# A change to a kernel

A Trainium2 kernel in raw Bass. Each change is traced through the code before it is run; then its result is given, and at the end why.

## The inputs

From the reference program:

~~~python
kernel_name = 'mk_conv_attn_hybrid_d4_conv_nchw512_r4_86b449'
~~~

The reference program's inputs, by name, type and shape:

~~~text
x: float32 [16, 128, 32, 32]
L0_conv_conv_w: float32 [128, 8, 3, 3]
L0_conv_bn1_gamma: float32 [128]
L0_conv_bn1_beta: float32 [128]
L0_conv_bn2_gamma: float32 [128]
L0_conv_bn2_beta: float32 [128]
L0_conv_prelu_a: float32 [128]
L1_conv_w_qkv: float32 [384, 128]
L1_conv_w_dw: float32 [384, 1, 5, 5]
L1_conv_w_pw: float32 [48, 8, 8]
L1_conv_w_proj: float32 [128, 256]
L1_conv_bn_gamma: float32 [128]
L1_conv_bn_beta: float32 [128]
L2_attn_wq_s: float32 [128, 128]
L2_attn_wk_s: float32 [128, 128]
L2_attn_wv_r: float32 [128, 32]
L2_attn_wq_r: float32 [128, 128]
L2_attn_wk_ret: float32 [16, 16]
L2_attn_w_out: float32 [128, 128]
L2_ffn_router_w: float32 [11, 128]
L2_ffn_W1: float32 [6, 128, 341]
L2_ffn_b1: float32 [6, 341]
L2_ffn_W2: float32 [6, 341, 128]
L2_ffn_b2: float32 [6, 128]
L3_attn_Wq: float32 [128, 4096]
L3_attn_bq: float32 [4096]
L3_attn_Wk: float32 [128, 1024]
L3_attn_bk: float32 [1024]
L3_attn_Wv: float32 [128, 1024]
L3_attn_bv: float32 [1024]
L3_attn_Wo: float32 [1024, 128]
L3_attn_bo: float32 [128]
L3_ffn_gate_w: float32 [1, 128, 8]
L3_ffn_experts: float32 [8, 128, 128]
~~~

## The kernel

This version passes the check below. Parts that the changes do not touch are left out, as marked.

~~~python
from contextlib import ExitStack
import concourse.bass as bass
from concourse import mybir
F32 = mybir.dt.float32
BF16 = mybir.dt.bfloat16
ALU = mybir.AluOpType
ACT = mybir.ActivationFunctionType
AX = mybir.AxisListType
C = 128
B = 16
HW = 32
N = HW * HW
T = B * N
CH = 512
# ... lines 15 to 17 left out
    def __init__(self, eng, sem, base=0):
        self.eng, self.sem, self.base, self.n = eng, sem, base, 0
# ... lines 20 to 23 left out
class Mem:
# ... lines 25 to 33 left out
    def sb(self, name, shape, dt=F32):
        return self.ctx.enter_context(self.nc.sbuf_tensor(f"{self.tag}_{name}", shape, dt))
    def ps(self, name, shape, dt=F32):
        return self.ctx.enter_context(self.nc.psum_tensor(f"{self.tag}_{name}", shape, dt))
    def sem(self, name):
        self.sems.append(self.nc.alloc_semaphore(f"{self.tag}_{name}"))
        return self.sems[-1]
# ... lines 41 to 44 left out
def block_mask(g, out, k):
    cols = out.shape[1]
    view = out.rearrange("p (b k) -> p b k", k=k)
# ... lines 48 to 54 left out
        s = m.sem("step")
# ... lines 56 to 73 left out
def phase_conv(nc, K, D, X):
    P = HW + 2
    TAPS = 9
    CIN = 8
    NW = CIN * TAPS
    with Mem(nc, "conv") as m:
        Y = m.sb("Y", [C, T])
# ... lines 81 to 92 left out
        acc = [m.ps(f"acc{u}", [C, CH]) for u in range(2)]
# ... lines 94 to 105 left out
        acc_ready, stat_done, acc_saved = m.sem("acc_ready"), m.sem("stat_done"), m.sem("acc_saved")
# ... lines 107 to 117 left out
        with nc.Block() as block:
# ... lines 119 to 169 left out
            def _(v):
# ... lines 171 to 228 left out
                with v.Fori(0, NCH // 2) as i:
                    for h in range(2):
                        v.wait_ge(acc_saved, 2 * i + h + 1 + 2)
                        v.bn_stats(stats[:, bass.ds(2 * i + h, 1), :],
                                   Y[:, bass.ds((2 * i + h) * CH, CH)]).then_inc(stat_done, 1)
# ... lines 234 to 260 left out
            def _(a):
# ... lines 262 to 265 left out
                a.sem_inc(acc_saved, 2)
                def signs(b, u):
                    a.activation(img[u][:, 1:HW + 1, 1:HW + 1],
                                 X[:, bass.ds(b * N, N)].rearrange("c (y x) -> c y x", x=HW), ACT.Sign,
                                 bias=sm[:, 9, bass.ds(b, 1)], scale=sm[:, 8, bass.ds(b, 1)]).then_inc(img_ready, 1)
                def save(b, h):
                    a.wait_ge(acc_ready, 2 * b + h + 1)
                    a.copy(Y[:, bass.ds(b * N + h * CH, CH)], acc[h][:, :]).then_inc(acc_saved, 1)
# ... lines 274 to 284 left out
                def affine(b):
                    yb = Y[:, bass.ds(b * N, N)]
                    a.activation(yb, yb, ACT.Identity, bias=sm[:, 10, bass.ds(b, 1)], scale=S2).then_inc(lin_ready, 1)
# ... lines 288 to 301 left out
                for b in (B - 2, B - 1):
                    a.wait_ge(res_ready, b - 1)
                    negative_part(b, b % 2)
# ... lines 305 to 316 stand in the diff
    import numpy as np
    w = w_dw.reshape(16, PARTS, HD, 5, 5).transpose(1, 0, 2, 3, 4).reshape(PARTS, 4, 32, 5, 5)
    w = w[1:]
    out = np.zeros((4, 32, 2, 4, NG), w.dtype)
    seen = set()
    for g, (gy, gx) in enumerate(PLACES):
        for t, (py, px) in enumerate(PATTERN):
            y, x = gy + py, gx + px
# ... lines 325 to 330 stand in the diff
    if not isinstance(value, int) or value > 0:
        eng.wait_ge(sem, value)
def over_batches(eng, batch):
    batch(0, 0, 0)
    batch(1, 1, 0)
    with eng.Fori(1, B // 2 - 1) as i:
        for u in range(2):
# ... lines 338 to 356 stand in the diff
        wqkv = m.sb("wqkv", [C, PARTS, C])
        wproj = m.sb("wproj", [C, 2, C])
        pwt = m.sb("pwt", [C, PARTS, 4, 32])
        dwt = m.sb("dwt", [C, 2, 4, NG])
        taps = m.sb("taps", [C, TAPS])
        wpq = m.sb("wpq", [C, C])
        dwq = m.sb("dwq", [C, N])
        mask32 = m.sb("mask32", [C, 32])
        wagg = m.sb("wagg", [C, 2, 4, NG, 32])
        densel = m.sb("densel", [C, 2, 32])
# ... lines 367 to 369 left out
        rep = m.sb("rep", [C, 2, 4, REP])
        agg = m.sb("agg", [C, 2, N])
        q_base = [m.sb(f"qb{u}", [C, N]) for u in range(2)]
        q_agg = m.sb("qa", [C, N])
        kT = m.sb("kT", [C, 9, C])
        vT = m.sb("vT", [C, 9, C + 2])
        num_w = [m.sb(f"nw{u}", [C, C]) for u in range(3)]
        den_w = [m.sb(f"dw{u}", [C, 32]) for u in range(3)]
        ksum = m.sb("ksum", [C, 1])
        rec = m.sb("rec", [C, CH])
        recs = [m.sb(f"recs{u}", [C, CH]) for u in range(2)]
# ... lines 381 to 392 stand in the diff
        acc_ready, acc_saved = m.sem("acc_ready"), m.sem("acc_saved")
        rep_in = {p: m.sem(f"rep_in{p}") for p in (1, 2)}
        tap_done = m.sem("tap_done")
        tp_ready, tp_saved = m.sem("tp_ready"), m.sem("tp_saved")
        vk_ready, vk_saved = m.sem("vk_ready"), m.sem("vk_saved")
        q_ready = m.sem("q_ready")
        den_ready, den_read, rec_ready = m.sem("den_ready"), m.sem("den_read"), m.sem("rec_ready")
        nb_ready, rb_ready, recs_ready, o_ready = (m.sem(x) for x in ("nb_ready", "rb_ready", "recs_ready", "o_ready"))
        y_mm, y_saved, y_stat = m.sem("y_mm"), m.sem("y_saved"), m.sem("y_stat")
        y_out = [m.sem("y_out0"), m.sem("y_out1")]
        def window(u, p, dy, dx, rows=HW):
            at = MARGIN + dy * SIDE + dx
            return pad[u][:, p, at:at + rows * SIDE].rearrange("c (y x) -> c y x", x=SIDE)[:, :, 0:HW]
        def interior(u, p, row, rows):
            return window(u, p, 2 + row, 2, rows)
# ... lines 408 to 412 left out
        def acc_aggregate(b, last):
            return 12 * b + (6 if last else 12)
        def tp_base(b):
            return 10 * b - 4 if not isinstance(b, int) or b else 0
        def tp_aggregate(b, last):
            return 10 * b + (6 if last else 12)
        def vk_base(b):
            return 2 * b - 1 if not isinstance(b, int) or b else 0
        def vk_aggregate(b, last):
            return 2 * b + (1 if last else 2)
        with nc.Block() as block:
            @block.sync
            def _(sp):
                sp.dma_start(wqkv[:, :, :], D["w_qkvT"]).then_inc(w_in, 16)
                sp.dma_start(wproj[:, :, :], D["w_projT"]).then_inc(w_in, 16)
# ... lines 428 to 430 left out
                def replicate(b, u):
                    for p in (1, 2):
                        sp.wait_ge(acc_saved, 12 * b + 2 * p if not isinstance(b, int) or b else 2 * p + 2)
                        for j in range(4):
                            for t in range(4):
                                sp.dma_start(rep[32 * t:32 * t + 32, p - 1, j, :],
                                             pad[u][32 * j:32 * j + 32, p, SHIFTS[t]:SHIFTS[t] + REP]).then_inc(rep_in[p], 16)
                over_batches(sp, lambda b, u, last: replicate(b, u))
            @block.gpsimd
            def _(g):
# ... lines 441 to 456 left out
                with g.Fori(0, B) as b:
                    for h in range(2):
                        g.wait_ge(y_saved, 2 * b + h + 1)
                        g.dma_start(D["proj"][:, bass.ds(b * N + h * CH, CH)], y[h][:, :]).then_inc(y_out[h], 16)
# ... lines 461 to 463 left out
            def _(pe):
                pe.wait_ge(w_in, 80)
                pe.wait_ge(wagg_ready, 1)
                pe.wait_ge(const_ready, 1)
                def project(b):
# ... lines 469 to 498 stand in the diff
                        c = step[2]
                        p, lo, hi = fills(9 if base else 8)[c]
                        n = tp_base(b) if base else tp_aggregate(b, last)
                        if c == 0:
                            pe.wait_ge(acc_saved, (acc_project(b) if base else acc_aggregate(b, last)) + 6)
# ... lines 504 to 508 left out
                        for r in range(lo, hi):
                            source = pad[u][:, p, ROW0 + r * C:ROW0 + (r + 1) * C] if base else agg[:, p - 1, r * C:(r + 1) * C]
                            done = pe.transpose(tp[c % 2][:, r - lo, :], source, K["ident"][:, :])
# ... lines 512 to 527 stand in the diff
                                at = 32 * (2 * h + z)
                                done = pe.matmul(dp[at:at + 32, :], w[:, :], q[:, h * CH:(h + 1) * CH], start=True, stop=True)
                        done.then_inc(den_ready, 1)
                    elif kind == "nr":
                        h = step[1]
                        pe.wait_ge(rec_ready, b + 1)
                        if h == 0:
                            pe.wait_ge(tp_saved, tp_aggregate(b, True) + 4 if last or isinstance(b, int) and b == B - 2
                                       else tp_base(b + 2) + 4)
# ... lines 537 to 539 left out
                        for z in range(2):
                            at = 32 * (2 * h + z)
                            done = pe.matmul(rb[z][:, :], spread[at:at + 32, :], rec[at:at + 32, :], start=True, stop=True)
                        done.then_inc(rb_ready, 1)
                        for z, (w, q) in enumerate(((num_w[u], q_base[u]), (num_w[2], q_agg))):
                            for r in range(4):
                                rows, out = slice(32 * r, 32 * r + 32), (r + z) % 4 * 32
                                done = pe.matmul(nb[z][out:out + 32, :], w[rows, rows], q[rows, h * CH:(h + 1) * CH],
                                                 start=True, stop=True)
                        done.then_inc(nb_ready, 1)
# ... lines 550 to 574 stand in the diff
                v.wait_ge(w_in, 80)
                step(v.reduce_sum(mask32[:, :], K["mask8"][:, :].rearrange("p (t c) -> p c t", t=4), AX.X))
                step(v.tensor_tensor(wpq[:, :], pwt[:, 0, :, :].rearrange("p j c -> p (j c)"), K["mask8"][:, :], ALU.mult))
# ... lines 578 to 580 left out
                for p in range(2):
                    step(v.tensor_tensor(wagg[:, p, :, :, :],
                                         pwt[:, p + 1, :, :].rearrange("p j (o c) -> p j o c", o=1).to_broadcast([C, 4, NG, 32]),
                                         dwt[:, p, :, :].rearrange("p j (g o) -> p j g o", o=1).to_broadcast([C, 4, NG, 32]),
                                         ALU.mult))
                v.sem_inc(wagg_ready, 1)
                step(v.memset(densel[:, :, :], 0.0))
                for s in range(2):
                    step(v.tensor_copy(densel[:, s, 16 * s:16 * s + 16], K["mask8"][:, 0:C:HD]))
                v.wait_ge(const_ready, 1)
                def work(step, b, u, last):
                    kind = step[0]
                    base = "base" in step
# ... lines 594 to 604 stand in the diff
                        v.wait_ge(den_read, b + 1)
                        v.reciprocal(rec[:, :], rec[:, :]).then_inc(rec_ready, 1)
                    elif kind == "nr":
                        h = step[1]
                        v.wait_ge(nb_ready, 2 * b + h + 1)
                        wait_if(v, y_mm, 2 * b + h)
                        for z in range(2):
                            v.wait_ge(recs_ready, 4 * b + 2 * h + z + 1)
                            v.tensor_tensor(o[z][:, :], nb[z][:, :], recs[z][:, :], ALU.mult).then_inc(o_ready, 1)
                def tap(b, u, t):
                    image = window(u, 0, *divmod(t, 5))
                    out = dwq[:, :].rearrange("c (y x) -> c y x", x=HW)
                    if t == 0:
                        wait_if(v, acc_ready, 12 * b + 6)
                        v.tensor_scalar(out, image, taps[:, 0:1], None, ALU.mult).then_inc(tap_done, 1)
                    else:
                        v.wait_ge(tap_done, TAPS * b + t)
                        v.scalar_tensor_tensor(out, image, taps[:, t:t + 1], out, ALU.mult, ALU.add).then_inc(tap_done, 1)
                def statistics(b):
                    for h in range(2):
                        v.wait_ge(y_saved, 2 * b + h + 1)
                        v.bn_stats(stats[:, bass.ds(2 * b + h, 1), :], y[h][:, :]).then_inc(y_stat, 1)
                for step in BASE_STEPS:
# ... lines 628 to 638 stand in the diff
                        statistics(b - 1)
                over_batches(v, batch)
                for step in OUTPUTS:
                    work(step, B - 1, 1, True)
                statistics(B - 1)
            @block.scalar
            def _(a):
                a.wait_ge(pad_zero, 2)
                def project(b, u):
                    n = acc_project(b)
                    for c in range(6):
                        p, h = divmod(c, 2)
                        if h == 0 and (not isinstance(b, int) or b >= 2):
                            if p == 0:
                                a.wait_ge(tap_done, TAPS * (b - 1))
                            else:
# ... lines 655 to 661 stand in the diff
                    cols = slice(h * CH, (h + 1) * CH)
                    if part == 2:
                        a.activation(q_agg[:, cols], acc[h][:, :], ACT.Relu).then_inc(acc_saved, 1)
# ... lines 665 to 671 stand in the diff
                        p, lo, hi = fills(9 if base else 8)[c]
                        n, k = (tp_base(b), vk_base(b)) if base else (tp_aggregate(b, last), vk_aggregate(b, last))
                        if c == 0:
                            wait_if(a, vk_ready, k)
                        a.wait_ge(tp_ready, n + c + 1)
                        if p == 1:
                            a.activation(kT[:, lo:hi, :], tp[c % 2][:, 0:hi - lo, :], ACT.Relu).then_inc(tp_saved, 1)
                        else:
                            a.copy(vT[:, lo:hi, 0:C], tp[c % 2][:, 0:hi - lo, :]).then_inc(tp_saved, 1)
                    elif step[0] == "nr":
                        h = step[1]
                        a.wait_ge(rb_ready, 2 * b + h + 1)
                        for z in range(2):
                            wait_if(a, o_ready, 4 * b + 2 * h + z - 1)
                            a.copy(recs[z][:, :], rb[z][:, :]).then_inc(recs_ready, 1)
                    elif step[0] == "y":
                        h = step[1]
# ... lines 689 to 695 stand in the diff
                def batch(b, u, last):
# ... lines 697 to 704 stand in the diff
                        chunk(b, c, last)
                over_batches(a, batch)
                for step in OUTPUTS:
                    work(step, B - 1, True)
def phase_linatt_norm(nc, K, D, X):
    with Mem(nc, "lan") as m:
        y = [m.sb(f"y{u}", [C, 2 * N]) for u in range(2)]
# ... lines 712 to 719 left out
        W = 2 * N
        NT = T // W
        with nc.Block() as block:
            @block.sync
            def _(sp):
                def load(k, u):
                    sp.dma_start(y[u][:, :], D["proj"][:, bass.ds(k * W, W)]).then_inc(y_in[u], 16)
# ... lines 727 to 763 left out
def over(eng, total, step, r=2, peel=1):
    for n in range(r * peel):
        step(n, n % r, False)
    with eng.Fori(peel, total // r - 1) as i:
        for u in range(r):
            step(r * i + u, u, False)
    for n in range(total - r, total):
        step(n, n % r, n == total - 1)
# ... lines 772 to 774 left out
    def __init__(self, m, K, X, r=2):
        self.K, self.X, self.r = K, X, r
# ... lines 777 to 844 left out
def phase_attn_prep(nc, K, D, X):
    R = 4
    with Mem(nc, "ap") as m:
# ... lines 848 to 853 left out
        part = [m.sb(f"part{w}", [C, 2, 3, CH], BF16) for w in range(R)]
# ... lines 855 to 865 left out
        with nc.Block() as block:
# ... lines 867 to 892 left out
                def step(n, w, last):
                    ln.gpsimd(g, n, w % 2)
                    if not isinstance(n, int) or n > 1:
                        lows(n - 2, (w - 2) % R)
# ... lines 897 to 900 left out
            def _(pe):
# ... lines 902 to 905 left out
                def step(n, u, last):
                    ln.tensor_back(pe, n, u)
                    if ahead(n):
                        ln.tensor_front(pe, n + 2, u)
                    pe.wait_ge(ln.saved, n + 1)
                    for z, w in enumerate((wq, wk)):
                        wait_if(pe, left1, 2 * n - 1 + z)
                        pe.matmul(pz[z][:, :], w[:, :], xc[u][:, :], start=True, stop=True).then_inc(z_ready, 1)
                    for h in range(2):
                        wait_if(pe, uv_saved, 2 * n - 1 + h)
                        for r in range(2):
                            k = 2 * h + r
                            done = pe.matmul(puv[h][:, r, :], xc[u][:, k * C:(k + 1) * C], wuv[:, :], start=True, stop=True)
                        done.then_inc(uv_ready, 1)
# ... lines 920 to 931 left out
                def step(n, w, last):
                    u = w % 2
                    wait_if(v, uv_ready, 2 * n - 2)
                    ln.vector_save(v, n, xc[u][:, :])
                    if not isinstance(n, int) or n > 0:
                        results(n - 1, (w - 1) % R)
                    if ahead(n):
                        ln.vector_stats(v, n + 2, u)
# ... lines 940 to 955 left out
                def step(n, w, last):
                    if not isinstance(n, int) or n > 0:
                        mids(n - 1, (w - 1) % R)
                    if not last:
                        ln.scalar(a, n + 1, (w + 1) % 2)
                    if ahead(n, 3):
                        ln.sync(a, n + 3, (w + 1) % 2)
                    for z in range(2):
                        a.wait_ge(z_ready, 2 * n + z + 1)
                        wait_if(a, z_out[w], 16 // R * (n - w))
                        a.activation(part[w][:, z, 0, :], pz[z][:, :], ACT.Copy, scale=SCALE if z == 0 else 1.0).then_inc(high, 1)
# ... lines 967 to 978 left out
SLOTS = 4
# ... lines 980 to 989 left out
def side_work(k, first, last):
    post = not first
    work = []
# ... lines 993 to 1012 left out
def phase_attn(nc, K, D, X):
# ... lines 1014 to 1018 left out
    with Mem(nc, "at") as m:
# ... lines 1020 to 1039 left out
        den = m.ps("den", [C, CH])
# ... lines 1041 to 1059 left out
        def side_at(b, what, last=False):
# ... lines 1061 to 1083 left out
        with nc.Block() as block:
            @block.sync
            def _(sp):
# ... lines 1087 to 1093 left out
                def rows(b, u, z):
# ... lines 1095 to 1132 left out
            def _(g):
# ... lines 1134 to 1140 left out
                def retrieve(b, h, part, tokens):
                    done = (0, 1, 4, 7, 7, 9, 10)[part]
# ... lines 1143 to 1231 left out
                def values(b, u, k):
                    g, j = divmod(k, 8)
                    if k == 0:
                        pe.wait_ge(rv_in[u], 8 * (b - u) + 16)
                    if j == 0:
                        wait_if(pe, num_saved, 4 * b + g)
                    pe.wait_ge(p_ready, HEADS * b + 4 * k + 4)
                    for i in range(QUAD):
                        last = pe.matmul(num[32 * i:32 * i + 32, :], rvt[u][:, j, :], P[k % SLOTS][:, i, :],
                                         start=(j == 0), stop=(j == 7))
                    last.then_inc(pv_done, 1)
# ... lines 1243 to 1391 left out
def phase_norm(nc, K, X, Y, tag, tokens=None):
    with Mem(nc, tag) as m:
        R = 4
# ... lines 1395 to 1405 left out
                def step(n, u, last):
                    if tokens is None:
                        ln.scalar(a, n, u)
                        return
                    wait_if(a, tok_out[u], 16 // R * (n - u))
                    ln.scalar(a, n, u)
                    a.wait_ge(ln.xt_ready, n + 1)
                    a.dma_start(tokens[bass.ds(n * CH, CH), :].rearrange("(r p) c -> p r c", p=C), ln.xt[u][:, :, :])\
                     .then_inc(tok_out[u], 16)
# ... lines 1415 to 1420 left out
                def step(n, u, last):
                    ln.tensor_back(pe, n, u)
                    if ahead(n, R):
                        ln.tensor_front(pe, n + R, u)
# ... lines 1425 to 1429 left out
                def step(n, u, last):
                    ln.vector_save(v, n, Y[:, bass.ds(n * CH, CH)])
                    if ahead(n, R):
                        ln.vector_stats(v, n + R, u)
# ... lines 1434 to 1439 left out
FT = 16
# ... lines 1441 to 1446 left out
        for j, part in enumerate(parts):
            w[i, j] = part / 6
    return w
def phase_router(nc, K, D, Y, wcol, b2w):
    with Mem(nc, "rt") as m:
# ... lines 1452 to 1465 left out
        px = m.ps("px", [C, FT, B])
# ... lines 1467 to 1537 left out
def phase_ffn(nc, K, D, X, Y, wcol, b2w):
    R = 4
    LEAD = 2
    with Mem(nc, "ff") as m:
# ... lines 1542 to 1551 left out
        with nc.Block() as block:
# ... lines 1553 to 1558 left out
            def _(pe):
# ... lines 1560 to 1565 left out
                def batch(b, u, last):
                    pe.wait_ge(w2_ready, b + 1)
                    for j in range(ITEMS):
# ... lines 1569 to 1576 left out
                        done = pe.matmul(po[half][:, :], w2s[u][:, f, :], hs[j % R][:, :],
# ... lines 1578 to 1610 left out
def phase_gqa(nc, K, D, X, Y):
    GH = G8 * H4
    TL = N // C
    with Mem(nc, "gq") as m:
# ... lines 1615 to 1647 left out
        with nc.Block() as block:
# ... lines 1649 to 1654 left out
                def step(b, u, last):
                    wait_if(sp, s_mm, b - 1)
                    sp.dma_start(ys[u][:, :], Y[:, bass.ds(b * N, N)]).then_inc(y_in[u], 16)
                over(sp, B, step)
            @block.tensor
            def _(pe):
# ... lines 1661 to 1691 left out
                def step(b, u, last):
                    if not isinstance(b, int) or b + 2 < B:
                        scores(b + 2, u)
                    pe.wait_ge(a_ready, b + 1)
                    for h in range(2):
                        wait_if(pe, x_ready, 2 * b - 1 + h)
                        pe.matmul(po[h][:, :], A[u][:, :], Y[:, bass.ds(b * N + h * CH, CH)], start=True, stop=True).then_inc(o_mm, 1)
                    if not last:
                        sums(b + 1)
# ... lines 1701 to 1707 left out
            def _(v):
# ... lines 1709 to 1764 left out
                def step(b, u, last):
                    st = Chain(v, dstep, NW * b + FIRST)
                    if not last:
                        below_max(b + 1, st)
                    mixing(b, u, st)
                    if not last:
                        weights(b + 1, st)
                        assert st.n == NW
                    for h in range(2):
                        v.wait_ge(o_mm, 2 * b + h + 1)
                        xb = X[:, bass.ds(b * N + h * CH, CH)]
                        v.scalar_tensor_tensor(xb, po[h][:, :], bias[u][:, :], xb, ALU.add, ALU.add).then_inc(x_ready, 1)
                over(v, B, step)
E8 = 8
ITERS = 8
# ... lines 1780 to 1786 stand in the diff
        G = m.sb("G", [C, NT, E8])
        tmp = m.sb("tmp", [C, NT, E8])
        cg = m.sb("cg", [C, NT, E8])
        mask = m.sb("mask", [C, NT, E8], BF16)
        oneb = m.sb("oneb", [C, C], BF16)
        lower = m.sb("lower", [C, C], BF16)
        uu = m.sb("uu", [C, NT])
        ss = m.sb("ss", [C, NT])
        vv = m.sb("vv", [C, E8])
        part = m.sb("part", [C, E8])
# ... lines 1797 to 1805 left out
        before = m.sb("before", [C, E8, NT])
# ... lines 1807 to 1810 left out
        rows = m.sb("rows", [C, E8, 2, C])
        tile_of, base, rank, tok = (m.sb(x, [C, E8]) for x in ("tile_of", "base", "rank", "tok"))
# ... lines 1813 to 1835 left out
        with nc.Block() as block:
            @block.sync
            def _(sp):
                sp.wait_ge(const_ready, 1)
                for j in range(4):
# ... lines 1841 to 1847 stand in the diff
            def _(g):
                step = Chain(g, pool)
                step(g.memset(gw[:, :, :], 0.0))
# ... lines 1851 to 1861 left out
            def _(pe):
                pe.wait_ge(g_in, 64)
                pe.wait_ge(const_ready, 2)
                def step(n, u, last):
                    wait_if(pe, g_copied, n - 1)
                    for j in range(4):
                        done = pe.matmul(pp[u][:, :, :].rearrange("p t e -> p (t e)"), gw[:, j, :],
                                         Y[:, bass.ds((4 * n + j) * CH, CH)], start=(j == 0), stop=(j == 3))
                    done.then_inc(g_mm, 1)
                    if not isinstance(n, int) or n:
                        tokens(n - 1, 1 - u)
                def tokens(n, u):
                    pe.wait_ge(g_copied, n + 1)
                    wait_if(pe, g_saved, n - 1)
                    for k in range(4):
                        done = pe.transpose(pq[u][:, :, :].rearrange("p t e -> p (t e)")[:, k * C:(k + 1) * C],
                                            gT[u][:, k * C:(k + 1) * C], K["ident"][:, :])
                    done.then_inc(g_tp, 1)
                over(pe, NG4, step, 2, 2)
                tokens(NG4 - 1, 1)
                for i in range(ITERS):
                    pe.wait_ge(v_ready, i + 1)
                    pe.matmul(pr[:, :], K["ones"][:, :], part[:, :], start=True, stop=True).then_inc(pe_s, 1)
# ... lines 1885 to 1900 left out
                for e in range(E8):
                    h, at = e // 4, slice((e % 4) * C, (e % 4 + 1) * C)
# ... lines 1903 to 1911 left out
            def _(a):
                def step(n, u, last):
                    a.wait_ge(g_mm, n + 1)
                    wait_if(a, g_tp, n - 1)
                    a.copy(gT[u][:, :], pp[u][:, :, :].rearrange("p t e -> p (t e)")).then_inc(g_copied, 1)
                over(a, NG4, step)
            @block.vector
            def _(v):
# ... lines 1920 to 2001 left out
                for h in range(2):
                    four = slice(4 * h, 4 * h + 4)
                    for dst, bank in ((onehotT[:, four, :], pp), (rows[:, four, 0, :], pq), (rows[:, four, 1, :], pw)):
# ... lines 2005 to 2007 left out
                pair = [flat(found[k]).rearrange("p (e z n) -> p e z n", z=2, n=C) for k in range(4)]
                for k in range(4):
# ... lines 2010 to 2034 stand in the diff
            @block.gpsimd
            def _(g):
                for e in range(E8):
                    g.indirect_dma_start(got[:, e, :], None, D["tokens"], bass.IndirectOffsetOnAxis(ap=ids[:, e:e + 1], axis=0))\
                     .then_inc(got_in, 16)
                for e in range(E8):
# ... lines 2041 to 2057 stand in the diff
                    pe.wait_ge(got_in, 16 * E8)
                    wait_if(pe, t_saved, e - 1)
                    pe.transpose(pt[e % 2][:, :], got[:, e, :], K["ident"][:, :]).then_inc(t_ready, 1)
                pe.wait_ge(e_in, 16)
                for e in range(E8):
                    pe.wait_ge(t_saved, e + 1)
# ... lines 2064 to 2076 stand in the diff
                    v.wait_ge(t_ready, e + 1)
                    v.tensor_copy(gotT[:, e, :], pt[e % 2][:, :]).then_inc(t_saved, 1)
                for e in range(E8):
                    v.wait_ge(o_mm, e + 1)
                    v.tensor_scalar(give[:, e, :], po[e % 2][:, :], ws[:, e:e + 1], None, ALU.mult).then_inc(o_saved, 1)
                def step(b, u, last):
                    for h in range(2):
                        v.wait_ge(x_mm, 2 * b + h + 1)
                        xb = X[:, bass.ds(b * N + h * CH, CH)]
                        v.tensor_tensor(xb, xb, px[u][h][:, :, :].rearrange("p r c -> p (r c)"), ALU.add).then_inc(x_ready, 1)
                over(v, B, step)
            @block.scalar
            def _(a):
                def step(b, u, last):
                    a.wait_ge(x_ready, 2 * b + 2)
                    a.dma_start(D["out"][bass.ds(b, 1)].rearrange("o c n -> c (o n)"), X[:, bass.ds(b * N, N)]).then_inc(out[u], 16)
# ... lines 2093 to 2095 left out
def build(nc, D):
    with ExitStack() as ctx:
        def sb(name, shape, dt=F32):
            return ctx.enter_context(nc.sbuf_tensor(name, shape, dt))
        K = {"ident": sb("ident", [C, C]), "ones": sb("ones", [C, C]),
             "neghalf": sb("neghalf", [C, C]), "mask8": sb("mask8", [C, C]),
             "eps": sb("eps", [C, 4]), "negone": sb("negone", [C, 4]),
             "stats": sb("bnstats", [C, NCH, 6])}
        X = sb("X", [C, T])
# ... lines 2105 to 2107 left out
        D["res"] = nc.dram_tensor("res", [T, C], F32).ap()
# ... lines 2109 to 2115 left out
        with Mem(nc, "ffn") as m:
            Y = m.sb("Y", [C, T])
            wcol, b2w = m.sb("wcol", [C, FT, B]), m.sb("b2w", [C, B])
            phase_norm(nc, K, X, Y, "n2")
            phase_router(nc, K, D, Y, wcol, b2w)
            phase_ffn(nc, K, D, X, Y, wcol, b2w)
        with Mem(nc, "gqa") as m:
            Y = m.sb("Y", [C, T])
            phase_norm(nc, K, X, Y, "n3")
# ... lines 2125 to 2134 stand in the diff
    w = x["L0_conv_conv_w"]
    out = {"x": x["x"].reshape(B, C, N),
           "conv_w": w.reshape(C, 72),
# ... lines 2138 to 2142 left out
    out["w_projT"] = np.stack([w[:, 0], np.roll(w[:, 1], 32, axis=0)], axis=1)
# ... lines 2144 to 2176 left out
    arrays, D = {}, {}
    for name, a in data.items():
        arrays[f"in_{name}_dram"] = a
        D[name] = nc.dram_tensor(f"in_{name}_dram", a.shape, mybir.dt.from_np(a.dtype), kind="ExternalInput").ap()
# ... lines 2181 to 2184 left out
~~~

## The check

Each version is built for the chip and then run in the instruction-level simulator with its race detector on. The run must end, and the outputs must be finite and agree with the reference within bounds. A version can fail by a data race, a semaphore race, a deadlock, NaN or inf, wrong values, a read of memory that it has not written, or a refusal by the build. The simulator fills memory that was never written with NaN and refuses most reads of bytes that still belong to an earlier tile.

## Change 1, to the kernel above

~~~diff
--- before.py
+++ after.py
@@ -305,12 +305,16 @@
 HD = 8
 PARTS = 3
 SIDE = 36
-PATTERN = ((0, 0), (0, 1), (0, 3), (1, 3))
-PLACES = ((0, 1), (0, 0), (1, -1), (1, 1), (2, 0), (3, -1), (3, 1), (4, 0))
-NG = len(PLACES)
+PATTERN = ((0, 0), (0, 1), (0, 2), (0, 3))
+PLACES = tuple((y, 0) for y in range(5))
+SINGLES = tuple((y, 4) for y in range(5))
+NF = len(PLACES)
+NG = NF + len(SINGLES)
+SLOTS = 4 * NF + len(SINGLES)
+FIRST_SINGLE = 2 * NF
 SHIFTS = tuple(SIDE * y + x for y, x in PATTERN)
 MARGIN = 1
-REP = SIDE * SIDE + 2
+REP = SIDE * SIDE + 6
 PAD = MARGIN + REP + max(SHIFTS) + 2
 EPS_ATT = 1e-15
 def tap_weights(w_dw):
@@ -325,6 +329,9 @@
             if 0 <= y < 5 and 0 <= x < 5 and (y, x) not in seen:
                 seen.add((y, x))
                 out[t, :, :, :, g] = w[:, :, :, y, x].transpose(2, 0, 1)
+    for s, (y, x) in enumerate(SINGLES):
+        seen.add((y, x))
+        out[:, :, :, :, NF + s] = w[:, :, :, y, x].transpose(2, 0, 1)
     assert len(seen) == 25
     return out.reshape(C, 2, 4, NG)
 def wait_if(eng, sem, value):
@@ -338,19 +345,18 @@
             batch(2 * i + u, u, 0)
     batch(B - 2, 0, 0)
     batch(B - 1, 1, 1)
-SLOT = {0: [("tp", "agg", 0), ("tp", "agg", 1)], 2: [("tp", "agg", 2), ("tp", "agg", 3)], 5: [("vk", "agg")],
-        8: [("den",), ("tp", "base", 0), ("tp", "base", 1)], 10: [("tp", "base", 2), ("tp", "base", 3)],
-        14: [("nr", 0)], 18: [("y", 0), ("nr", 1)], 22: [("y", 1), ("tp", "base", 4), ("tp", "base", 5)],
-        26: [("vk", "base")]}
+SLOT = {0: [("tp", "agg", 0), ("tp", "agg", 1)], 2: [("tp", "agg", 2), ("tp", "agg", 3)], 4: [("vk", "agg")],
+        6: [("den",), ("tp", "base", 0), ("tp", "base", 1)], 8: [("tp", "base", 2), ("tp", "base", 3)],
+        12: [("nr", 0)], 17: [("y", 0), ("nr", 1)], 21: [("y", 1), ("tp", "base", 4), ("tp", "base", 5)],
+        23: [("vk", "base")]}
 BASE_STEPS = [s for g in sorted(SLOT) for s in SLOT[g] if "base" in s]
 OUTPUTS = [s for g in sorted(SLOT) for s in SLOT[g] if "base" not in s]
 TAPS = 25
-EARLY = 4
-BUSY = (5, 6, 8, 9, 10, 11, 14, 15, 18, 26, 27)
-TAP_AFTER = [g for g in range(4 * NG) if g not in BUSY]
-assert EARLY + len(TAP_AFTER) == TAPS
+TAPS_AT = {4: 12, 6: 1, 12: 5, 17: 6, 21: 1}
+DRAIN_AT = {FIRST_SINGLE + len(SINGLES) - 1: (0, 1), SLOTS - NF - 1: (2,), SLOTS - 1: (3,)}
+assert sum(TAPS_AT.values()) == TAPS
 def slot_work(first, last):
-    for g in range(4 * NG):
+    for g in range(SLOTS):
         yield g, [s for s in SLOT.get(g, ()) if not (last if "base" in s else first)]
 def phase_linatt(nc, K, D, X):
     with Mem(nc, "la") as m:
@@ -381,12 +387,12 @@
         o = [m.sb(f"o{u}", [C, CH]) for u in range(2)]
         y = [m.sb(f"y{u}", [C, CH]) for u in range(2)]
         stats = K["stats"]
-        acc = [m.ps(f"acc{u}", [C, CH]) for u in range(2)]
+        acc = [m.ps(f"acc{u}", [C, CH]) for u in range(4)]
         rb = [m.ps(f"rb{u}", [C, CH]) for u in range(2)]
         tp = [bank[:, :].rearrange("p (r c) -> p r c", c=C) for bank in rb]
-        vkp = m.ps("vkp", [C, CH])
         nb = [m.ps(f"nb{u}", [C, CH]) for u in range(2)]
-        dp = m.ps("dp", [C, CH])
+        vkp = {"agg": acc[3], "base": acc[1]}
+        dp, yp = acc[2], acc[0]
         w_in = m.sem("w_in")
         pool, vec = m.sem("pool"), m.sem("vec")
         const_ready, pad_zero, wagg_ready = m.sem("const_ready"), m.sem("pad_zero"), m.sem("wagg_ready")
@@ -469,30 +475,60 @@
                     n = acc_project(b)
                     for c in range(6):
                         p, h = divmod(c, 2)
-                        wait_if(pe, acc_saved, n + c - 1)
-                        pe.matmul(acc[h][:, :], wqkv[:, p, :], X[:, bass.ds(b * N + h * CH, CH)],
+                        wait_if(pe, acc_saved, n + c - 3)
+                        if c == 3 and isinstance(b, int) and b == 1:
+                            pe.wait_ge(vk_saved, 1)
+                        pe.matmul(acc[(c + 2) % 4][:, :], wqkv[:, p, :], X[:, bass.ds(b * N + h * CH, CH)],
                                   start=True, stop=True).then_inc(acc_ready, 1)
-                def group(b, n, i):
-                    c, g = divmod(i, NG)
+                def view(rows, p, h, j, gy, gx):
+                    at = MARGIN + (gy + 16 * h) * SIDE + gx
+                    return rep[rows, p - 1, j, at:at + 16 * SIDE].rearrange("c (y x) -> c y x", x=SIDE)[:, :, 0:HW]
+                def four_taps(b, n, c, g, last):
                     p, h = c // 2 + 1, c % 2
-                    if g == 0:
-                        pe.wait_ge(rep_in[p], 256 * b + 256)
-                        wait_if(pe, acc_saved, n + c - 1)
-                    gy, gx = PLACES[g]
-                    at = MARGIN + (gy + 16 * h) * SIDE + gx
+                    if g == 0 and c < 2:
+                        if h == 0:
+                            pe.wait_ge(rep_in[1], 256 * b + 256)
+                        wait_if(pe, acc_saved, n if last else n + c - 3)
+                    if g == NF - 1 and c == 1:
+                        pe.wait_ge(rep_in[2], 256 * b + 256)
+                        wait_if(pe, acc_saved, n)
+                        if not isinstance(b, int) or b:
+                            pe.wait_ge(den_read, b)
+                            pe.wait_ge(vk_saved, vk_aggregate(b - 1, False) + 1)
                     for j in range(4):
-                        view = rep[:, p - 1, j, at:at + 16 * SIDE].rearrange("c (y x) -> c y x", x=SIDE)
-                        last = pe.matmul(acc[h][32 * j:32 * j + 32, :], wagg[:, p - 1, j, g, :],
-                                         view[:, :, 0:HW], start=(g == 0), stop=(g == NG - 1))
-                    if g == NG - 1:
-                        last.then_inc(acc_ready, 1)
-                def queries(b, n):
+                        done = pe.matmul(acc[c][32 * j:32 * j + 32, :], wagg[:, p - 1, j, g, :],
+                                         view(slice(0, C), p, h, j, *PLACES[g]),
+                                         start=(c < 2 and g == 0), stop=(c >= 2 and g == NF - 1))
+                    if c >= 2 and g == NF - 1:
+                        done.then_inc(acc_ready, 1)
+                def one_tap(s):
+                    y, x = SINGLES[s]
+                    for c in (2, 3, 0, 1):
+                        p, h = c // 2 + 1, c % 2
+                        rows = slice(32 * c, 32 * c + 32)
+                        for j in range(4):
+                            done = pe.matmul(acc[c][32 * j:32 * j + 32, :], wagg[rows, p - 1, j, NF + s, :],
+                                             view(rows, p, h, j, y - PATTERN[c][0], x - PATTERN[c][1]),
+                                             start=(c >= 2 and s == 0), stop=(c < 2 and s == len(SINGLES) - 1))
+                        if c < 2 and s == len(SINGLES) - 1:
+                            done.then_inc(acc_ready, 1)
+                def taps_at(b, n, i, last):
+                    if i < FIRST_SINGLE:
+                        four_taps(b, n, *divmod(i, NF), last)
+                    elif i < FIRST_SINGLE + len(SINGLES):
+                        one_tap(i - FIRST_SINGLE)
+                    else:
+                        four_taps(b, n, *divmod(i - len(SINGLES), NF), last)
+                def queries(b, n, last):
                     pe.wait_ge(tap_done, TAPS * b + TAPS)
+                    wait_if(pe, y_saved, 2 * b)
                     for h in range(2):
-                        wait_if(pe, acc_saved, n + 4 + h - 1)
+                        pe.wait_ge(acc_saved, n + 1 + h)
+                        if h == 1 and not last:
+                            pe.wait_ge(vk_saved, vk_base(b + 1) + 1)
                         pe.matmul(acc[h][:, :], wpq[:, :], dwq[:, h * CH:(h + 1) * CH], start=True, stop=True)\
                           .then_inc(acc_ready, 1)
-                def work(step, b, u, last):
+                def work(step, b, u, last, n_acc):
                     kind = step[0]
                     base = "base" in step
                     if kind == "tp":
@@ -512,16 +548,16 @@
                         done.then_inc(tp_ready, 1)
                     elif kind == "vk":
                         tiles = 9 if base else 8
-                        n, k = (tp_base(b), vk_base(b)) if base else (tp_aggregate(b, last), vk_aggregate(b, last))
+                        n = tp_base(b) if base else tp_aggregate(b, last)
+                        pe.wait_ge(acc_saved, n_acc + 2 if base else n_acc)
                         pe.wait_ge(tp_saved, n + len(fills(tiles)))
-                        wait_if(pe, vk_saved, k)
                         for r in range(tiles):
-                            done = pe.matmul(vkp[:, 0:C + 1], kT[:, r, :], vT[:, r, 0:C + 1],
+                            done = pe.matmul(vkp[step[1]][:, 0:C + 1], kT[:, r, :], vT[:, r, 0:C + 1],
                                              start=(r == 0), stop=(r == tiles - 1))
                         done.then_inc(vk_ready, 1)
                     elif kind == "den":
                         pe.wait_ge(vk_saved, vk_aggregate(b, last) + 1)
-                        wait_if(pe, y_saved, 2 * b)
+                        pe.wait_ge(acc_saved, n_acc)
                         pe.wait_ge(q_ready, b + 1)
                         for h in range(2):
                             for z, (w, q) in enumerate(((den_w[u], q_base[u]), (den_w[2], q_agg))):
@@ -550,25 +586,26 @@
                     else:
                         h = step[1]
                         pe.wait_ge(o_ready, 4 * b + 2 * h + 2)
+                        pe.wait_ge(acc_saved, n_acc + 1)
                         if h == 1:
                             pe.wait_ge(y_saved, 2 * b + 1)
-                        pe.matmul(dp[:, :], wproj[:, 0, :], o[0][:, :], start=True, stop=False)
-                        pe.matmul(dp[:, :], wproj[:, 1, :], o[1][:, :], start=False, stop=True).then_inc(y_mm, 1)
+                        pe.matmul(yp[:, :], wproj[:, 0, :], o[0][:, :], start=True, stop=False)
+                        pe.matmul(yp[:, :], wproj[:, 1, :], o[1][:, :], start=False, stop=True).then_inc(y_mm, 1)
                 project(0)
                 for step in BASE_STEPS:
-                    work(step, 0, 0, False)
+                    work(step, 0, 0, False, 4)
                 def batch(b, u, last):
                     if not last:
                         project(b + 1)
                     n = acc_aggregate(b, last)
                     for i, steps in slot_work(isinstance(b, int) and b == 0, last):
-                        group(b, n, i)
+                        taps_at(b, n, i, last)
                         for step in steps:
-                            work(step, b + 1 if "base" in step else b - 1, 1 - u, False)
-                    queries(b, n)
+                            work(step, b + 1 if "base" in step else b - 1, 1 - u, False, n)
+                    queries(b, n, last)
                 over_batches(pe, batch)
                 for step in OUTPUTS:
-                    work(step, B - 1, 1, True)
+                    work(step, B - 1, 1, True, acc_aggregate(B - 1, True) + 4)
             @block.vector
             def _(v):
                 step = Chain(v, vec)
@@ -594,11 +631,12 @@
                     if kind == "vk":
                         w, s = (u, 0) if base else (2, 1)
                         v.wait_ge(vk_ready, (vk_base(b) if base else vk_aggregate(b, last)) + 1)
+                        v.tensor_tensor(num_w[w][:, :], vkp[step[1]][:, 0:C], K["mask8"][:, :], ALU.mult)
+                        v.tensor_scalar(den_w[w][:, :], densel[:, s, :], vkp[step[1]][:, C:C + 1], None, ALU.mult)\
+                         .then_inc(vk_saved, 1)
                         if base:
                             v.tensor_scalar(q_base[u][:, :].rearrange("c (y x) -> c y x", x=HW), interior(u, 0, 0, HW),
                                             0.0, None, ALU.max).then_inc(q_ready, 1)
-                        v.tensor_tensor(num_w[w][:, :], vkp[:, 0:C], K["mask8"][:, :], ALU.mult)
-                        v.tensor_scalar(den_w[w][:, :], densel[:, s, :], vkp[:, C:C + 1], None, ALU.mult).then_inc(vk_saved, 1)
                     elif kind == "den":
                         v.wait_ge(den_ready, b + 1)
                         v.tensor_scalar(rec[:, :], dp[:, :], EPS_ATT, None, ALU.add).then_inc(den_read, 1)
@@ -628,11 +666,11 @@
                     work(step, 0, 0, False)
                 def batch(b, u, last):
                     first = isinstance(b, int) and b == 0
-                    for t in range(EARLY):
-                        tap(b, u, t)
+                    t = 0
                     for i, steps in slot_work(first, last):
-                        if i in TAP_AFTER:
-                            tap(b, u, EARLY + TAP_AFTER.index(i))
+                        for t in range(t, t + TAPS_AT.get(i, 0)):
+                            tap(b, u, t)
+                        t += i in TAPS_AT
                         for step in steps:
                             work(step, b + 1 if "base" in step else b - 1, 1 - u, False)
                     if not first:
@@ -655,7 +693,7 @@
                                 a.wait_ge(rep_in[p], 256 * (b - 1))
                                 a.wait_ge(tp_ready, tp_base(b - 2) + 3 * p)
                         a.wait_ge(acc_ready, n + c + 1)
-                        a.copy(interior(u, p, 16 * h, 16), acc[h][:, :].rearrange("c (y x) -> c y x", x=HW)).then_inc(acc_saved, 1)
+                        a.copy(interior(u, p, 16 * h, 16), acc[(c + 2) % 4][:, :].rearrange("c (y x) -> c y x", x=HW)).then_inc(acc_saved, 1)
                 def chunk(b, c, last):
                     a.wait_ge(acc_ready, acc_aggregate(b, last) + c + 1)
                     part, h = c // 2, c % 2
@@ -665,7 +703,7 @@
                     else:
                         if h == 0:
                             wait_if(a, tp_ready, tp_aggregate(b - 1, False) + 2 * part + 2 if not isinstance(b, int) or b else 0)
-                        a.copy(agg[:, part, cols], acc[h][:, :]).then_inc(acc_saved, 1)
+                        a.copy(agg[:, part, cols], acc[c][:, :]).then_inc(acc_saved, 1)
                 def work(step, b, last):
                     if step[0] == "tp":
                         base, c = "base" in step, step[2]
@@ -689,7 +727,7 @@
                         a.wait_ge(y_mm, 2 * b + h + 1)
                         wait_if(a, y_stat, 2 * b + h - 1)
                         wait_if(a, y_out[h], 16 * b)
-                        a.copy(y[h][:, :], dp[:, :]).then_inc(y_saved, 1)
+                        a.copy(y[h][:, :], yp[:, :]).then_inc(y_saved, 1)
                 project(0, 0)
                 for step in BASE_STEPS:
                     work(step, 0, False)
@@ -697,8 +735,8 @@
                     if not last:
                         project(b + 1, 1 - u)
                     for i, steps in slot_work(isinstance(b, int) and b == 0, last):
-                        if i % NG == NG - 1:
-                            chunk(b, i // NG, last)
+                        for c in DRAIN_AT.get(i, ()):
+                            chunk(b, c, last)
                         for step in steps:
                             work(step, b + 1 if "base" in step else b - 1, False)
                     for c in (4, 5):
@@ -1780,7 +1818,7 @@
 TOP = N // E8
 NT = T // C
 CLIP = 1e-10
-def phase_route(nc, K, D, Y, ids, ws):
+def phase_route(nc, K, D, Y, ids, places, ws):
     with Mem(nc, "sk") as m:
         gw = m.sb("gw", [C, 4, C])
         gT = [m.sb(f"gT{u}", [C, CH]) for u in range(2)]
@@ -1841,7 +1879,7 @@
                     sp.dma_start(gw[:, j, 32 * j:32 * j + E8], D["gate_w"]).then_inc(g_in, 16)
                 sp.wait_ge(const_ready, 2)
                 for k in range(NT // 16):
-                    sp.dma_start(D["res"][k * 16 * C:(k + 1) * 16 * C, :].rearrange("(t p) c -> p t c", p=C),
+                    sp.dma_start(D["res"].rearrange("(p t) c -> p t c", p=C)[:, 16 * k:16 * k + 16, :],
                                  zeros[:, :, :]).then_inc(zero_out, 16)
                 sp.wait_ge(zero_out, 16 * (NT // 16))
             @block.gpsimd
@@ -2010,25 +2048,26 @@
                     step(v.tensor_tensor(sel[:, 2 * k:2 * k + 2, :], pair[k][:, :, 0, :], bc_n(rank[:, 2 * k:2 * k + 2]), ALU.is_le))
                 step(v.reduce_sum(tok[:, :], sel[:, :, :], AX.X))
                 step(v.scalar_tensor_tensor(ids[:, :], tile_of[:, :], float(C), tok[:, :], ALU.mult, ALU.add))
+                step(v.scalar_tensor_tensor(places[:, :], tok[:, :], float(NT), tile_of[:, :], ALU.mult, ALU.add))
                 step(v.tensor_tensor(sel[:, :, :], token[:, :].rearrange("p (o n) -> p o n", o=1).to_broadcast([C, E8, C]),
                                      bc_n(tok[:, :]), ALU.is_equal))
                 for k in range(4):
                     step(v.tensor_tensor(sel[:, 2 * k:2 * k + 2, :], sel[:, 2 * k:2 * k + 2, :], pair[k][:, :, 1, :], ALU.mult))
                 step(v.reduce_sum(ws[:, :], sel[:, :, :], AX.X))
-def phase_experts(nc, K, D, X, ids, ws):
+def phase_experts(nc, K, D, X, ids, places, ws):
     TI = N // C
     with Mem(nc, "ex") as m:
         ew = m.sb("ew", [C, E8, C])
         got = m.sb("got", [C, E8, C])
         gotT = m.sb("gotT", [C, E8, C])
         give = m.sb("give", [C, E8, C])
-        rows = [m.sb(f"rows{u}", [C, TI, C]) for u in range(2)]
+        rows = [m.sb(f"rows{u}", [C, TI, C]) for u in range(4)]
         pt = [m.ps(f"pt{u}", [C, C]) for u in range(2)]
         po = [m.ps(f"po{u}", [C, C]) for u in range(2)]
         px = [[m.ps(f"px{u}{h}", [C, 4, C]) for h in range(2)] for u in range(2)]
         e_in, got_in = m.sem("e_in"), m.sem("got_in")
         t_ready, t_saved, o_mm, o_saved, added = (m.sem(x) for x in ("t_ready", "t_saved", "o_mm", "o_saved", "added"))
-        rows_in = [m.sem("rows_in0"), m.sem("rows_in1")]
+        rows_in = [m.sem(f"rows_in{u}") for u in range(4)]
         out = [m.sem("out0"), m.sem("out1")]
         x_mm, x_ready = m.sem("x_mm"), m.sem("x_ready")
         with nc.Block() as block:
@@ -2041,17 +2080,17 @@
                     g.wait_ge(o_saved, e + 1)
                     if e:
                         g.wait_ge(added, 16 * e)
-                    g.indirect_dma_start(D["res"], bass.IndirectOffsetOnAxis(ap=ids[:, e:e + 1], axis=0), give[:, e, :], None,
+                    g.indirect_dma_start(D["res"], bass.IndirectOffsetOnAxis(ap=places[:, e:e + 1], axis=0), give[:, e, :], None,
                                          compute_op=ALU.add).then_inc(added, 16)
             @block.sync
             def _(sp):
                 sp.dma_start(ew[:, :, :], D["experts"]).then_inc(e_in, 16)
                 sp.wait_ge(added, 16 * E8)
                 def step(b, u, last):
-                    wait_if(sp, x_mm, 2 * b - 2)
-                    sp.dma_start(rows[u][:, :, :], D["res"][bass.ds(b * N, N), :].rearrange("(t p) c -> p t c", p=C))\
+                    wait_if(sp, x_mm, 2 * b - 6)
+                    sp.dma_start(rows[u][:, :, :], D["res"].rearrange("(p t) c -> p t c", p=C)[:, bass.ds(b * TI, TI), :])\
                       .then_inc(rows_in[u], 16)
-                over(sp, B, step)
+                over(sp, B, step, 4)
             @block.tensor
             def _(pe):
                 for e in range(E8):
@@ -2064,13 +2103,13 @@
                     wait_if(pe, o_saved, e - 1)
                     pe.matmul(po[e % 2][:, :], gotT[:, e, :], ew[:, e, :], start=True, stop=True).then_inc(o_mm, 1)
                 def step(b, u, last):
-                    pe.wait_ge(rows_in[u], 8 * (b - u) + 16)
+                    pe.wait_ge(rows_in[u], 4 * (b - u) + 16)
                     for h in range(2):
                         wait_if(pe, x_ready, 2 * b + h - 3)
                         for r in range(4):
-                            done = pe.transpose(px[u][h][:, r, :], rows[u][:, 4 * h + r, :], K["ident"][:, :])
+                            done = pe.transpose(px[u % 2][h][:, r, :], rows[u][:, 4 * h + r, :], K["ident"][:, :])
                         done.then_inc(x_mm, 1)
-                over(pe, B, step)
+                over(pe, B, step, 4)
             @block.vector
             def _(v):
                 for e in range(E8):
@@ -2125,10 +2164,11 @@
             phase_gqa(nc, K, D, X, Y)
         with Mem(nc, "moe") as m:
             Y = m.sb("Y", [C, T])
-            ids, ws = m.sb("ids", [C, E8], mybir.dt.int32), m.sb("ws", [C, E8])
+            ids, places = (m.sb(x, [C, E8], mybir.dt.int32) for x in ("ids", "places"))
+            ws = m.sb("ws", [C, E8])
             phase_norm(nc, K, X, Y, "n4", D["tokens"])
-            phase_route(nc, K, D, Y, ids, ws)
-            phase_experts(nc, K, D, X, ids, ws)
+            phase_route(nc, K, D, Y, ids, places, ws)
+            phase_experts(nc, K, D, X, ids, places, ws)
 def layout(inputs):
     import numpy as np
     x = {k: np.asarray(v) for k, v in inputs.items()}
~~~

### Trace

1. The hunks, in order.
 - Constants: five `PLACES`, five `SINGLES`, `NF`, `NG`, `SLOTS`, `FIRST_SINGLE`, `REP`.
 - `tap_weights`: the single taps fill groups 5 to 9.
 - Schedule: `SLOT`, `TAPS_AT`, `DRAIN_AT`, and `slot_work` now ranges over `SLOTS`.
 - PSUM: four `acc` banks; `vkp`, `dp`, `yp` become aliases of them.
 - Tensor: `project`, `four_taps`, `one_tap`, `taps_at`, `queries`, `work` with `n_acc`, `batch`.
 - Vector: the `vk` order is changed and taps come from `TAPS_AT`.
 - Scalar: bank indices and `DRAIN_AT`.
 - Route and experts: `places`, a partition-major view of `res`, four `rows` buffers.

2. Constants at definition time. NF = 5, NG = 10, `SLOTS = 4 * NF + len(SINGLES)` = 25, FIRST_SINGLE = 10. `DRAIN_AT` gets keys 14: (0, 1), 19: (2,), 24: (3,). `TAPS_AT` sums 12 + 1 + 5 + 6 + 1 = 25, so its assert holds. The 20 places in groups of four plus five singles cover 25 taps, so the other assert holds too.

3. PSUM space: `acc` 4, `rb` 2, `nb` 2 gives 8 banks of 2 KiB, exactly what the Trainium skill's PSUM page allows. `vkp`, `dp` and `yp` allocate nothing. The count closes.

4. Start-up on the tensor queue. `project(0)` writes banks 2, 3, 0, 1, 2, 3 with waits of c - 3: c = 4 waits for 1 save, c = 5 for 2, which frees banks 2 and 3. Then `BASE_STEPS` runs, taken from `sorted(SLOT)` and so independent of `SLOTS`. Its `vk` step waits `acc_saved` >= 4 + 2 = 6 and writes `acc[1]`.
 Question: does `project(1)`, whose c = 0 waits for only about 3 saves on bank 2, overwrite c = 4 of the previous projection? The 6 saves were already waited for on the same queue, so no. Its c = 3 writes bank 1, where `vkp["base"]` lives; `pe.wait_ge(vk_saved, 1)` covers that, because the vector engine reads both outputs of `vkp` before that increment. Start-up closes.

5. The name `SLOTS`. `slot_work` reads it when called: `for g in range(SLOTS):`. Question: is the module name still 25 at that time? Further down the same file, at top level just before `side_work`, stands `SLOTS = 4`, used by `phase_attn` in `P[k % SLOTS]`. Module level code runs fully before `build` calls the phases. A function looks a global up at call time, and `slot_work` has no local or default of that name. So during `phase_linatt` the value is 4. The passing code used `4 * NG` = 32 here and never met this name. `DRAIN_AT` was computed earlier with 25 and keeps keys 14, 19, 24.

6. Batch 0 on the tensor queue with `slot_work` yielding 0, 1, 2, 3. After `project(1)`, n = `acc_aggregate(0, 0)` = 12. `taps_at` with i = 0..3 gives `divmod(i, 5)` = (0, 0) to (0, 3): only bank 0, part 1, half 0. The i = 0 call waits `rep_in[1]` >= 256 and `acc_saved` >= 9, which project's third save of batch 1 gives (6 + 3). No call reaches c >= 2 or `one_tap`, so `acc_ready` gets no increment from the aggregation. Slots 0 and 2 hold only `agg` steps, filtered out for `first`. Next is `queries(0, 12, 0)`: `pe.wait_ge(tap_done, TAPS * b + TAPS)` = 25.

7. Batch 0 on the vector queue. `TAPS_AT` keys are 4, 6, 12, 17, 21. For i = 0..3, `TAPS_AT.get(i, 0)` is 0, so `tap` is never called and `tap_done` stays 0. The only producers of `tap_done` are the two branches of `tap`. Batch 1 likewise emits no taps; then `if not first: statistics(b - 1)` waits `y_saved` >= 1. The `y` steps sit in slots 17 and 21, so they are not emitted before that point. The vector queue stops there.

8. Batch 0 on the scalar queue. `project(1, 1)` saves six chunks and `acc_saved` reaches 12. For i = 0..3, `DRAIN_AT.get` is empty. Then `for c in (4, 5)` calls `chunk(0, c, 0)`, which waits `acc_ready` >= 12 + 4 + 1 = 17. The producers so far are twelve projections, so the value is 12. Only `queries` would add more, and it waits as in step 6. Tensor waits for vector's taps, vector waits for scalar's y saves, scalar waits for tensor. No left-out line shown as a tap can be there, since the vector batch body stands whole in the diff and the print.

9. Question: would a race or a bad read fire before the stall? The emitted aggregation touches `acc[0]` only after its projection save, reads `rep` after `rep_in[1]`, and its largest window for g = 3, h = 0 starts at 1 + 3 * 36, inside `REP`. `SHIFTS` are 0, 1, 2, 3, and `PAD` grows with `REP`. Weights `wagg` are guarded by `wagg_ready`, waited for at the head of the tensor block. Replication of batch 1 is behind `rep_in` and save counts whose extra guards against tensor reads are not fully shown. In batch 1, sp waits `acc_saved` >= 14 for p = 1, and the count halts at 12. So no second copy can overwrite `rep` before the stall. This closes.

10. Later phases: `places` = tok * 64-type stride plus tile matches the `(p t)` view, T / 128 = 128 tiles per partition row. `rows` with four buffers waits `x_mm` >= 2b - 6, which is the last transpose of batch b - 4. Both look consistent, and neither is reached.

11. Weighing. The bank rotation and the routing layout look sound where traced. The shadowed `SLOTS` is certain on every schedule: 4 slots instead of 25, no tap issued, and `tap_done` >= 25 unmet. The forecast is a hang in the linear attention phase, ahead of any output comparison.

Verdict before the run: it deadlocks (chance of passing: 4 in 100).

### Result

The version deadlocked.

~~~text
DeadlockException: Deadlock detected!
simulate(): machine quiescent with 9 timeline(s) still parked — deadlock:
  The program has branches, so an instruction said to be still to come may never run.
  Core 0: PE is stuck at I-1124 (EventSemaphore, just before kernel.py:529): la_tap_done (Sem110) is 0 and must be >= 25. Nothing found on this core adds to it under that name.
  Core 0: DVE is stuck at I-1648 (BNStats, kernel.py:664): la_y_saved (Sem124) is 0 and must be >= 1. ACT I-2023 (TensorCopy, kernel.py:730) would add 1, but comes 110 instructions after I-1777, where ACT is stuck; 1 more instruction would add to it.
  Core 0: ACT is stuck at I-1777 (Activation, kernel.py:702): la_acc_ready (Sem106) is 12 and must be >= 17. PE I-1125 (Matmult, kernel.py:529) would add 1, but comes 1 instruction after I-1124, where PE is stuck; 35 more instructions would add to it.
  Core 0: PL is stuck at I-22982 (FusedRegOps, just before kernel.py:466): la_y_saved (Sem124) is 0 and must be >= 1. ACT I-2023 (TensorCopy, kernel.py:730) would add 1, but comes 110 instructions after I-1777, where ACT is stuck; 1 more instruction would add to it.
  Core 0: SP is stuck at I-789 (DMACopy, kernel.py:442): la_acc_saved (Sem107) is 12 and must be >= 14. ACT I-1777 (Activation, kernel.py:702) would add 1, but ACT is stuck at it; 
~~~

## Trying a fix

Step 5 found it: `slot_work` reads the later `SLOTS = 4` instead of 25, which leaves PE at `la_tap_done` 0 of 25, DVE at `la_y_saved` 0 of 1 and ACT at `la_acc_ready` 12 of 17. The schedule length needs a name of its own.

~~~diff
--- before.py
+++ after.py
@@ -311,5 +311,5 @@
 NF = len(PLACES)
 NG = NF + len(SINGLES)
-SLOTS = 4 * NF + len(SINGLES)
+TAP_SLOTS = 4 * NF + len(SINGLES)
 FIRST_SINGLE = 2 * NF
 SHIFTS = tuple(SIDE * y + x for y, x in PATTERN)
@@ -354,8 +354,8 @@
 TAPS = 25
 TAPS_AT = {4: 12, 6: 1, 12: 5, 17: 6, 21: 1}
-DRAIN_AT = {FIRST_SINGLE + len(SINGLES) - 1: (0, 1), SLOTS - NF - 1: (2,), SLOTS - 1: (3,)}
+DRAIN_AT = {FIRST_SINGLE + len(SINGLES) - 1: (0, 1), TAP_SLOTS - NF - 1: (2,), TAP_SLOTS - 1: (3,)}
 assert sum(TAPS_AT.values()) == TAPS
 def slot_work(first, last):
-    for g in range(SLOTS):
+    for g in range(TAP_SLOTS):
         yield g, [s for s in SLOT.get(g, ()) if not (last if "base" in s else first)]
 def phase_linatt(nc, K, D, X):
~~~

All three engines again walk 25 slots, so each batch issues 25 taps and six aggregate increments, while `phase_attn` keeps its 4. The repair takes no memory. The risk is what the hang hid: the four shared banks, the single-tap windows, and the new `res` layout. The largest window ends at 1300, inside `REP` of 1302, and the save counts before each bank's reuse match. Left-out guards remain the main doubt. Chance of passing: 86 in 100.

The patched version passed the check.

The run confirms the rename and, in the simulator, the bank sharing and routing layout behind it; nothing ran on a chip. No hunk was tested alone. The patch cures the fault, adds no wait and gives up nothing. No other printed name needs the same mending. "All three engines again walk 25 slots" is wrong in "again": the passing kernel walked `4 * NG` = 32.

## Why change 1 failed

The rule that decides the case is Python's: a function looks a global up when it is called, while a module-level expression such as `DRAIN_AT` keeps the value that it was built with. It comes from the language and the order of the printed lines. Before the change `slot_work` used `range(4 * NG)`, which `SLOTS = 4` could not touch. On a chip the emitted program would hang too: nothing in it raises `tap_done`.

The trace in hindsight. The forecast was right, by the real cause; step 5 decided it, and steps 6 and 7 hold.
Step 8: "Only `queries` would add more" is false. `queries` adds 2, giving 14; reaching 17 also takes increments from `project(2)`.
Step 10: "tok * 64-type stride" is false; the code multiplies by `float(NT)`, and NT = 16384 / 128 = 128.
Step 9: replication "is behind `rep_in`" is false; the printed `replicate` waits only for `acc_saved`. "`PAD` grows with `REP`" is true of the formula only: the largest shift falls from 39 to 3, so `PAD` falls from 1340 to 1308, which still covers the last copied column (3 + 1302 = 1305).

To carry over. When a change introduces a module-level constant that a function reads at call time, search the whole file for a later assignment of the same name, and note which uses were evaluated before it and which after.
